# A change to a kernel

A Trainium2 kernel in Tile. Each change is traced through the code before it is run; then its result is given, and at the end why.

## The inputs

From the reference program:

~~~python
kernel_name = 'mk_conv_seq_d2_conv_nchw384_93e2cc'
def setup_inputs(seed: int = 0):
    np.random.seed(seed)
    _w = jnp.asarray
    def _rec_inputs():
        import jax
        import jax.numpy as jnp
        _gk = jax.random.key(seed)
        x = 7.572e-06 + 1 * jax.random.normal(jax.random.fold_in(_gk, 1), (32, 384, 28, 28), jnp.float32)
        return x
    x = _rec_inputs()
    def _L0_conv_setup():
        import jax, jax.numpy as jnp
        import numpy as np
        C = 384
        H = 4 * C
        EPS_LN = 1e-06
        EPS_GRN = 1e-06
        key = jax.random.key(seed)
        ks = jax.random.split(key, 8)
        x = jax.random.normal(ks[0], (32, C, 28, 28), dtype=jnp.float32)
        dw_w = jax.random.normal(ks[1], (C, 1, 7, 7), dtype=jnp.float32) * 0.02
        dw_b = jnp.zeros((C,), dtype=jnp.float32)
        ln_g = jnp.ones((C,), dtype=jnp.float32)
        ln_b = jnp.zeros((C,), dtype=jnp.float32)
        w1 = jax.random.normal(ks[2], (C, H), dtype=jnp.float32) * 0.02
        b1 = jnp.zeros((H,), dtype=jnp.float32)
        grn_g = jnp.zeros((H,), dtype=jnp.float32)
        grn_b = jnp.zeros((H,), dtype=jnp.float32)
        w2 = jax.random.normal(ks[3], (H, C), dtype=jnp.float32) * 0.02
        b2 = jnp.zeros((C,), dtype=jnp.float32)
        return {'x': x, 'dw_w': dw_w, 'dw_b': dw_b, 'ln_g': ln_g, 'ln_b': ln_b, 'w1': w1, 'b1': b1, 'grn_g': grn_g, 'grn_b': grn_b, 'w2': w2, 'b2': b2}
    _L0_conv_all = _L0_conv_setup()
    _L0_conv_in = {k: v for k, v in _L0_conv_all.items() if k in ('dw_w', 'dw_b', 'ln_g', 'ln_b', 'w1', 'b1', 'grn_g', 'grn_b', 'w2', 'b2', )}
    del _L0_conv_all
    def _L1_conv_setup():
        import jax, jax.numpy as jnp
        import numpy as np
        B, C, H, W_SP = (32, 384, 64, 64)
        R = 8
        STD = 0.02
        key = jax.random.key(seed)
        ks = jax.random.split(key, 6)
        return {'x': jax.random.normal(ks[0], (B, C, H, W_SP), dtype=jnp.float32), 'W1': jax.random.normal(ks[1], (R, C), dtype=jnp.float32) * STD, 'W2_1': jax.random.normal(ks[2], (R, C // R), dtype=jnp.float32) * STD, 'W2_2': jax.random.normal(ks[3], (R,), dtype=jnp.float32) * STD, 'W3': jax.random.normal(ks[4], (R, C), dtype=jnp.float32) * STD, 'Wfc': jax.random.normal(ks[5], (C, 3 * R), dtype=jnp.float32) * STD}
    _L1_conv_all = _L1_conv_setup()
    _L1_conv_in = {k: v for k, v in _L1_conv_all.items() if k in ('W1', 'W2_1', 'W2_2', 'W3', 'Wfc', )}
    del _L1_conv_all
    return {
        "x": x,
        "L0_conv_dw_w": _L0_conv_in["dw_w"],
        "L0_conv_dw_b": _L0_conv_in["dw_b"],
        "L0_conv_ln_g": _L0_conv_in["ln_g"],
        "L0_conv_ln_b": _L0_conv_in["ln_b"],
        "L0_conv_w1": _L0_conv_in["w1"],
        "L0_conv_b1": _L0_conv_in["b1"],
        "L0_conv_grn_g": _L0_conv_in["grn_g"],
        "L0_conv_grn_b": _L0_conv_in["grn_b"],
        "L0_conv_w2": _L0_conv_in["w2"],
        "L0_conv_b2": _L0_conv_in["b2"],
        "L1_conv_W1": _L1_conv_in["W1"],
        "L1_conv_W2_1": _L1_conv_in["W2_1"],
        "L1_conv_W2_2": _L1_conv_in["W2_2"],
        "L1_conv_W3": _L1_conv_in["W3"],
        "L1_conv_Wfc": _L1_conv_in["Wfc"],
    }
~~~

## The kernel

This version passes the check below.

~~~python
from contextlib import ExitStack
import concourse.bass as bass
import concourse.tile as tile
from concourse import mybir
from concourse.masks import make_identity
from concourse._compat import with_exitstack
F32 = mybir.dt.float32
AF = mybir.ActivationFunctionType
ALU = mybir.AluOpType
AX = mybir.AxisListType
P = 128
C = 384
CB = C // P
FF = 4 * C
FB = FF // P
HW = 28
NT = HW * HW
NH = NT // 2
RH = HW // 2
R = 8
EPS = 1e-6
RW = 4
NJ = HW // RW
PW = P // RW
XC = 32
TC = 8
YC = 16
NB = P // XC
REACH = 3 * PW
MW = P + 2 * REACH
FL = MW + P
NLAST = XC // YC
FORMS = (
    ("p", None, "2b", "1b", ALU.subtract),
    ("q", None, "1a", "1b", ALU.add),
    ("w", "1b", "0b", "1b", ALU.add),
    ("r", None, "q", "2b", ALU.subtract),
    ("s", None, "r", "2a", ALU.subtract),
    ("t", None, "0b", "q", ALU.add),
    ("u", None, "t", "0a", ALU.add),
    ("v", None, "u", "2a", ALU.subtract),
    ("x", "0a", "v", "w", ALU.subtract),
    ("z", "0b", "v", "2b", ALU.subtract),
)
EARLY = 7
SLOTS = 6
STEPS = (
    ("0b", "+10-11", "G", 1, "-0b+1b"),
    ("0a", "+00", "D", 1, "-1a+0a"),
    ("p", "-20+21", "B", 1, "-2b"),
    ("s", "-02", "E", 1, "+0a"),
    ("r", "+02-20+21", "B", 0, "+2a"),
    ("2a", "-02+20+22", "E", 0, "+2a"),
    ("1a", "+01+20-21", "B", 0, "+0a"),
    ("t", "+00+10-11", "C", 1, "+0b"),
    ("x", "+20", "A", 1, "+2a"),
    ("u", "-00-10-12", "C", 0, "-1a"),
    ("v", "-12-20", "A", 0, "+1a"),
    ("w", "-11+20", "F", 1, "+1a-1b"),
    ("z", "+12", "A", 0, "-1b"),
    ("q", "+00-01-02+10-11", "B", 0, "-0b"),
    ("2b", "+12+20-21-22", "A", 0, "-2b"),
)
NS = len(STEPS)
UPSTEPS = (
    ("x", "+20", "A", 1, (("A", "copy", "2a"),)),
    ("p", "+20-21", "B", 1, (("B", "copy", "2b"),)),
    ("s", "-02", "C", 1, (("C", "copy", "0a"),)),
    ("v", "-12-20", "A", 0, (("A", "sub", "2b"),)),
    ("r", "-02+20-21", "B", 0, (("B", "sub", "2a"),)),
    ("2a", "-02+20+22", "C", 0, (("C", "add", "2a"),)),
    ("w", "-11+20", "A", 0, (("A", "copy", "E"),)),
    ("1a", "-01-20+21", "B", 0, (("B", "rsub", "E"),)),
    ("z", "-12", "D", 1, (("D", "add", "2b"),)),
    ("0b", "-10+11", "A", 0, (("A", "copy", "1b"), ("D", "rsub", "1b"))),
    ("0a", "-00", "B", 0, (("B", "sub", "0a"),)),
    ("t", "+00+10-11", "H", 1, (("H", "add", "E"),)),
    ("q", "-00+01+02-10+11", "A", 0, (("A", "plus", "0b"),)),
    ("u", "+00+10+12", "B", 0, (("B", "minus", "1a"),)),
    ("2b", "-12-20+21+22", "F", 1, (("F", "add", "2b"),)),
)
KT = FB // 3
def terms(text):
    return [
        (1 if text[i] == "+" else -1, int(text[i + 1]), text[i + 2])
        for i in range(0, len(text), 3)
    ]
@with_exitstack
def convnext_gate_kernel(
    ctx: ExitStack,
    tc: tile.TileContext,
    x: bass.AP,
    dw_w: bass.AP,
    cvec: bass.AP,
    w1: bass.AP,
    fvec: bass.AP,
    w2: bass.AP,
    aw: bass.AP,
    w22: bass.AP,
    wfcT: bass.AP,
    out: bass.AP,
):
    nc = tc.nc
    B = x.shape[0]
    N = NJ * B
    const = ctx.enter_context(tc.tile_pool(name="const", bufs=1))
    dram = ctx.enter_context(tc.tile_pool(name="dram", bufs=1, space=bass.MemoryType.DRAM))
    smp = ctx.enter_context(tc.tile_pool(name="smp", bufs=3))
    pss = ctx.enter_context(tc.tile_pool(name="pss", bufs=1, space=bass.MemoryType.PSUM))
    def small(name):
        return pss.tile([P, 512], F32, tag="small", name=name)
    fs = [dram.tile([P, FL], F32, name=f"fs_{cb}") for cb in range(CB)]
    NY = C // YC
    yd = dram.tile([P, NY - NLAST, B, NJ * YC], F32, name="yd")
    u1d = dram.tile([KT, P, NS, P], F32, name="u1d")
    u2d = dram.tile([NS, P, KT * P], F32, name="u2d")
    yl = dram.tile([P, NLAST, B, NJ * YC], F32, name="yl")
    dww = const.tile([P, CB, 49], F32, name="dww")
    nc.sync.dma_start(dww, dw_w.rearrange("(cb p) t -> p cb t", p=P))
    ident = const.tile([P, P], F32, name="ident")
    make_identity(nc, ident)
    cv = const.tile([P, 5, CB], F32, name="cv")
    nc.sync.dma_start(cv, cvec.rearrange("v (cb p) -> p v cb", p=P))
    _, lng_t, lnb_t, b2_t, w21_t = (cv[:, i, :] for i in range(5))
    fv = const.tile([P, 3, FB], F32, name="fv")
    b1_t, gg_t, gb_t = (fv[:, i, :] for i in range(3))
    ones_f = const.tile([P, P], F32, name="ones_f")
    nc.gpsimd.memset(ones_f, 1.0 / FF)
    eps_t = const.tile([P, 1], F32, name="eps_t")
    nc.gpsimd.memset(eps_t, EPS)
    yip = ctx.enter_context(tc.tile_pool(name="yip", bufs=1))
    yis = {}
    with ExitStack() as one:
        tp = one.enter_context(tc.tile_pool(name="tp", bufs=1))
        xip = one.enter_context(tc.tile_pool(name="xip", bufs=4))
        xtp = one.enter_context(tc.tile_pool(name="xtp", bufs=2))
        ufp = one.enter_context(tc.tile_pool(name="ufp", bufs=2))
        ycp = one.enter_context(tc.tile_pool(name="ycp", bufs=2))
        psx = one.enter_context(tc.tile_pool(name="psx", bufs=3, space=bass.MemoryType.PSUM))
        psc = one.enter_context(tc.tile_pool(name="psc", bufs=4, space=bass.MemoryType.PSUM))
        dwb = tp.tile([P, C], F32, name="dwb")
        nc.sync.dma_start(dwb, cvec[0:1, :].broadcast_to([P, C]))
        w1s = tp.tile([P, CB, FF], F32, name="w1s")
        w2s = tp.tile([P, FB, C], F32, name="w2s")
        tab = tp.tile([P, CB, FL], F32, name="tab")
        nc.vector.memset(tab, 0.0)
        t0 = REACH + P - 1 - 3 * PW - 3
        for cb in range(CB):
            nc.vector.tensor_copy(
                tab[:, cb, t0 : t0 + 7 * PW].rearrange("p (y x) -> p y x", x=PW)[:, :, :7],
                dww[:, cb, :].rearrange("p (y x) -> p y x", x=7),
            )
            nc.sync.dma_start(fs[cb], tab[:, cb, :])
        NT2 = 3
        T0 = P - REACH
        tmat = [tp.tile([P, TC, T0 + MW], F32, name=f"tmat_{i}") for i in range(NT2)]
        for t in tmat:
            nc.gpsimd.memset(t[:, :, :T0], 0.0)
        NK = C // TC
        def load_t(s):
            base = fs[s * TC // P]
            c0 = s * TC % P
            nc.sync.dma_start(
                tmat[s % NT2][:, :, T0:],
                bass.AP(
                    tensor=base.tensor,
                    offset=base.offset + c0 * FL,
                    ap=[[1, P], [FL, TC], [1, MW]],
                ),
            )
        NPAD = 2
        xpad = [tp.tile([P, HW, PW], F32, name=f"xpad_{i}") for i in range(NPAD)]
        for t in xpad:
            nc.gpsimd.memset(t[:, :, HW:], 0.0)
        NX = C // XC
        NG = B // NB
        GT = NX * NG
        xis = {}
        def load_x(i):
            k, g = divmod(i, NG)
            t = xis[i] = xip.tile([P, NT], F32, tag="xi", name=f"xi_{i}")
            base = x[g * NB, k * XC : k * XC + 1, :]
            nc.sync.dma_start(
                t,
                bass.AP(
                    tensor=base.tensor,
                    offset=base.offset,
                    ap=[[NT, XC], [C * NT, NB], [1, NT]],
                ),
            )
        def pad_x(i):
            nc.gpsimd.tensor_copy(
                xpad[i % NPAD][:, :, :HW], xis.pop(i).rearrange("p (r w) -> p r w", w=HW)
            )
        def turn_x(i, h, xt):
            g = i % NG
            xv = xt.rearrange("p c (j b) -> p j c b", j=NJ)
            j0, j1 = 4 * h, min(NJ, 4 * h + 4)
            pt = psx.tile([P, 4, P], F32, tag="pt", name=f"pt_{i}_{h}")
            for j in range(j0, j1):
                nc.tensor.transpose(
                    pt[:, j - j0, :],
                    xpad[i % NPAD][:, j * RW : (j + 1) * RW, :].rearrange("p r w -> p (r w)"),
                    ident,
                )
            nc.vector.tensor_copy(
                xv[:, j0:j1, :, g * NB : (g + 1) * NB],
                pt[:, : j1 - j0, :].rearrange("p j (c q) -> p j c q", q=NB),
            )
        def new_xt(k):
            return xtp.tile([P, XC, N], F32, tag="xt", name=f"xt_{k}")
        w1v = w1s.rearrange("p k (t m c) -> p t k m c", m=3, c=P)
        w2v = w2s.rearrange("p (t k) (m c) -> p t k m c", k=3, m=CB)
        def form_w(name, wv, text, dst):
            t = ufp.tile([P, KT, P], F32, tag="uf", name=name)
            for n, (sg, m, k) in enumerate(terms(text)):
                blk = wv[:, :, int(k), m, :]
                if n == 0:
                    nc.gpsimd.tensor_scalar(t, blk, float(sg), None, ALU.mult)
                else:
                    nc.gpsimd.tensor_tensor(t, t, blk, ALU.add if sg > 0 else ALU.subtract)
            nc.sync.dma_start(dst, t)
        for s in range(2):
            load_t(s)
        for i in range(4):
            load_x(i)
        nc.sync.dma_start(w1s, w1.rearrange("(cb p) f -> p cb f", p=P))
        xt = new_xt(0)
        for i in range(NG):
            pad_x(i)
            if i + 4 < GT:
                load_x(i + 4)
            for h in range(2):
                turn_x(i, h, xt)
        nc.sync.dma_start(w2s, w2.rearrange("(fb p) c -> p fb c", p=P))
        nc.sync.dma_start(fv, fvec.rearrange("v (fb p) -> p v fb", p=P))
        SK = XC // TC
        GS = NG // SK
        for s in range(NK):
            k, si = divmod(s, SK)
            if s + 2 < NK:
                load_t(s + 2)
            if si == 0:
                xn = new_xt(k + 1) if k + 1 < NX else None
            if s % 2 == 0:
                kt = s // 2
                yc = ycp.tile([P, B, NJ, YC], F32, tag="yc", name=f"yc_{kt}")
            t = tmat[s % NT2]
            for c2 in range(TC // 2):
                pc = psc.tile([P, 2, 256], F32, tag="pc", name=f"pc_{s}_{c2}")
                for ci in range(2):
                    c = 2 * c2 + ci
                    xc = xt[:, si * TC + c, :]
                    nc.tensor.matmul(pc[:, ci, :N], t[:, c, P : 2 * P], xc, start=True, stop=False)
                    nc.tensor.matmul(
                        pc[:REACH, ci, : N - B], t[:, c, 2 * P :], xc[:, B:], start=False, stop=False
                    )
                    nc.tensor.matmul(
                        pc[:, ci, B:N], t[:, c, :P], xc[:, : N - B], start=False, stop=True
                    )
                cc = s * TC + 2 * c2
                cy = cc % YC
                if c2 % 2:
                    nc.vector.tensor_tensor(
                        yc[:, :, :, cy : cy + 2].rearrange("p b j c -> p c j b"),
                        pc[:, :, :N].rearrange("p c (j b) -> p c j b", j=NJ),
                        dwb[:, cc : cc + 2].unsqueeze(2).unsqueeze(3).to_broadcast([P, 2, NJ, B]),
                        ALU.add,
                    )
                else:
                    for ci in range(2):
                        nc.scalar.activation(
                            yc[:, :, :, cy + ci].rearrange("p b j -> p j b"),
                            pc[:, ci, :N].rearrange("p (j b) -> p j b", j=NJ),
                            AF.Identity,
                            bias=dwb[:, cc + ci : cc + ci + 1],
                            scale=1.0,
                        )
                if xn is not None:
                    g, h = divmod(si * (TC // 2) + c2, 2)
                    i = (k + 1) * NG + g
                    if h == 0:
                        pad_x(i)
                        if i + 4 < GT:
                            load_x(i + 4)
                    turn_x(i, h, xn)
            if s % 2:
                yv = yc.rearrange("p b j c -> p b (j c)")
                if kt < NY - NLAST:
                    nc.sync.dma_start(yd[:, kt], yv)
                else:
                    nc.sync.dma_start(yl[:, kt - (NY - NLAST)], yv)
                    nc.vector.tensor_copy(yis[0][:, kt], yc[:, 0])
                if kt == NY - NLAST - 1:
                    yi = yis[0] = yip.tile([P, NY, NJ, YC], F32, tag="yi", name="yi_0")
                    nc.sync.dma_start(
                        yi[:, : NY - NLAST].rearrange("p k j c -> p k (j c)"), yd[:, :, 0, :]
                    )
            if si == SK - 1:
                xt = xn
            i = s // 2 - 2
            if 0 <= i < NS:
                if s % 2 == 0:
                    form_w(f"u1_{i}", w1v, UPSTEPS[i][1], u1d[:, :, i, :].rearrange("t p c -> p t c"))
                else:
                    form_w(
                        f"u2_{i}", w2v, STEPS[i][1], u2d[i].rearrange("p (t c) -> p t c", c=P)
                    )
    xp = ctx.enter_context(tc.tile_pool(name="xp", bufs=2))
    ynp = ctx.enter_context(tc.tile_pool(name="ynp", bufs=3))
    accp = ctx.enter_context(tc.tile_pool(name="accp", bufs=1))
    yp = ctx.enter_context(tc.tile_pool(name="yp", bufs=2))
    dp = ctx.enter_context(tc.tile_pool(name="dp", bufs=SLOTS))
    up1 = ctx.enter_context(tc.tile_pool(name="up1", bufs=2))
    up2 = ctx.enter_context(tc.tile_pool(name="up2", bufs=6))
    tep = ctx.enter_context(tc.tile_pool(name="tep", bufs=2))
    junkp = ctx.enter_context(tc.tile_pool(name="junkp", bufs=1))
    psz = ctx.enter_context(tc.tile_pool(name="psz", bufs=7, space=bass.MemoryType.PSUM))
    def bank(name):
        return psz.tile([P, 512], F32, tag="pz", name=name)
    gate = const.tile([P, 3, CB, 3 * R], F32, name="gate")
    nc.vector.memset(gate, 0.0)
    awt = const.tile([P, 2, CB, R], F32, name="awt")
    nc.sync.dma_start(awt, aw.rearrange("v (cb p) r -> p v cb r", p=P))
    nc.vector.tensor_scalar(gate[:, 0, :, 0:R], awt[:, 0], 1.0 / NT, None, ALU.mult)
    nc.vector.tensor_copy(gate[:, 2, :, 2 * R : 3 * R], awt[:, 1])
    w22b = const.tile([P, R], F32, name="w22b")
    nc.sync.dma_start(w22b, w22.broadcast_to([P, R]))
    grp = const.tile([P, CB, R], F32, name="grp")
    for cb in range(CB):
        nc.vector.tensor_scalar(grp[:, cb, :], w22b, w21_t[:, cb : cb + 1], None, ALU.mult)
    G = C // R
    grp_a = const.tile([P, CB, R], F32, name="grp_a")
    nc.gpsimd.affine_select(
        out=grp_a, in_=grp, pattern=[[P, CB], [-G, R]], compare_op=ALU.is_ge,
        fill=0.0, base=0, channel_multiplier=1,
    )
    grp_b = const.tile([P, CB, R], F32, name="grp_b")
    nc.gpsimd.affine_select(
        out=grp_b, in_=grp_a, pattern=[[-P, CB], [G, R]], compare_op=ALU.is_ge,
        fill=0.0, base=G - 1, channel_multiplier=-1,
    )
    nc.vector.tensor_copy(gate[:, 1, :, R : 2 * R], grp_b)
    wfc = const.tile([3 * R, C], F32, name="wfc")
    nc.sync.dma_start(wfc, wfcT)
    x_tiles, yts, sts, accs, pts, feats = {}, {}, {}, {}, {}, {}
    ssqs, gscs, gates, ys, ops = {}, {}, {}, {}, {}
    def load_x(b):
        xt = x_tiles[b] = xp.tile([P, CB, NT], F32, tag="x", name=f"x_{b}")
        nc.sync.dma_start(xt, x[b].rearrange("(cb p) n -> p cb n", p=P))
    def load_y(b):
        yi = yis[b] = yip.tile([P, NY, NJ, YC], F32, tag="yi", name=f"yi_{b}")
        yk = yi.rearrange("p k j c -> p k (j c)")
        nc.sync.dma_start(yk[:, : NY - NLAST], yd[:, :, b, :])
        nc.sync.dma_start(yk[:, NY - NLAST :], yl[:, :, b, :])
    def stats(b):
        bs = smp.tile([P, NJ, 6], F32, tag="bs", name=f"bs_{b}")
        mv = sts[b] = smp.tile([P, NJ, 2], F32, tag="mv", name=f"mv_{b}")
        for j in range(NJ):
            nc.vector.bn_stats(bs[:, j, :], yis[b][:, :, j, :])
        for j in range(NJ):
            nc.vector.bn_aggr(mv[:, j, :], bs[:, j, :])
    def std(b):
        mv = sts[b]
        sd = smp.tile([P, NJ], F32, tag="sd", name=f"sd_{b}")
        nc.scalar.activation(sd, mv[:, :, 1], AF.Sqrt, bias=eps_t, scale=1.0)
        rstd = smp.tile([P, NJ], F32, tag="rstd", name=f"rstd_{b}")
        nc.vector.reciprocal(rstd, sd)
        nmr = smp.tile([P, NJ], F32, tag="nmr", name=f"nmr_{b}")
        nc.vector.scalar_tensor_tensor(nmr, mv[:, :, 0], -1.0, rstd, ALU.mult, ALU.mult)
        sts[b] = rstd, nmr
    def turn(b, j):
        rstd, nmr = sts[b]
        h = j // 4
        if j == 0:
            accs[b] = accp.tile([P, CB, NT], F32, tag="acc", name=f"acc_{b}")
        if j % 4 == 0:
            pts[b] = [bank(f"py_{b}_{h}_{cb}") for cb in range(CB)]
        yn = ynp.tile([P, C], F32, tag="yn", name=f"yn_{b}_{j}")
        nc.scalar.activation(
            yn.rearrange("p (k c) -> p k c", c=YC), yis[b][:, :, j, :],
            AF.Identity, bias=nmr[:, j : j + 1], scale=rstd[:, j : j + 1],
        )
        for cb in range(CB):
            nc.tensor.transpose(
                pts[b][cb][:, j % 4 * P : (j % 4 + 1) * P], yn[:, cb * P : (cb + 1) * P], ident
            )
        if j % 4 < 3 and j < NJ - 1:
            return
        for cb in range(CB):
            nc.scalar.activation(
                accs[b][:, cb, h * 4 * RW * HW : (j + 1) * RW * HW].rearrange(
                    "p (r w) -> p r w", w=HW
                ),
                pts[b][cb][:, : (j % 4 + 1) * P]
                .rearrange("p (j q) -> p j q", q=P)[:, :, ::-1]
                .rearrange("p j (r w) -> p j r w", w=PW)[:, :, :, :HW],
                AF.Identity,
                bias=lnb_t[:, cb : cb + 1],
                scale=lng_t[:, cb : cb + 1],
            )
    def forms_up(b):
        acc = accs.pop(b)
        o = feats[b] = {
            f"{k}{'ab'[h]}": acc[:, k, h * NH : (h + 1) * NH] for k in range(CB) for h in range(2)
        }
        af = accp.tile([P, len(FORMS) - 1, NH], F32, tag="af", name=f"af_{b}")
        n = 0
        for name, place, in0, in1, op in FORMS:
            if name == "w":
                d = o[place]
            else:
                d = af[:, n, :]
                n += 1
            nc.gpsimd.tensor_tensor(d, o[in0], o[in1], op)
            o[name] = d
    def run(hooks, key):
        for fn in hooks.get(key, ()):
            fn()
    def gelu(b, f):
        y = ys[b][:, f, :]
        nc.scalar.activation(y, y, AF.Gelu, bias=b1_t[:, f : f + 1], scale=1.0)
    def square(b, f):
        if f == 0:
            ssqs[b] = smp.tile([P, FB], F32, tag="ssq", name=f"ssq_{b}")
        junk = junkp.tile([P, NT], F32, tag="junk", name=f"junk_{b}_{f}")
        nc.scalar.activation(junk, ys[b][:, f, :], AF.Square, accum_out=ssqs[b][:, f : f + 1])
    def up(b):
        o = feats.pop(b)
        ym = ys[b] = yp.tile([P, FB, NT], F32, tag="y", name=f"y_{b}")
        for t in range(KT):
            wt = up1.tile([P, NS, P], F32, tag="u1", name=f"u1_{b}_{t}")
            nc.sync.dma_start(wt, u1d[t])
            banks = {}
            z = {
                f"{m}{'ab'[h]}": ym[:, 3 * t + m, h * NH : (h + 1) * NH]
                for m in range(3)
                for h in range(2)
            }
            z["E"] = tep.tile([P, NH], F32, tag="te", name=f"te_{b}_{t}")
            for i, (opnd, _, bk, first, acts) in enumerate(UPSTEPS):
                if first:
                    banks[bk] = bank(f"ph_{b}_{t}_{bk}")
                nc.tensor.matmul(
                    banks[bk][:, :NH], wt[:, i, :], o[opnd],
                    start=(first == 1), stop=True, skip_group_check=True,
                )
                for src, how, to in acts:
                    p, d = banks[src][:, :NH], z[to]
                    if how == "copy":
                        nc.scalar.activation(d, p, AF.Identity)
                    elif how == "add":
                        nc.vector.tensor_tensor(d, d, p, ALU.add)
                    elif how == "sub":
                        nc.vector.tensor_tensor(d, d, p, ALU.subtract)
                    elif how == "rsub":
                        nc.vector.tensor_tensor(d, p, d, ALU.subtract)
                    elif how == "plus":
                        nc.vector.tensor_tensor(d, p, z["E"], ALU.add)
                    else:
                        nc.vector.tensor_tensor(d, p, z["E"], ALU.subtract)
                if i in (3, 7, 11):
                    m = (i - 3) // 4
                    if t >= 1:
                        gelu(b, 3 * (t - 1) + m)
                    if t >= 2:
                        square(b, 3 * (t - 2) + m)
    def grn(b):
        ssq = ssqs.pop(b)
        gx = smp.tile([P, FB], F32, tag="gx", name=f"gx_{b}")
        nc.scalar.activation(gx, ssq, AF.Sqrt)
        gs = smp.tile([P, 1], F32, tag="gs", name=f"gs_{b}")
        nc.vector.tensor_reduce(gs, gx, AX.X, ALU.add)
        pg = small(f"pg_{b}")
        nc.tensor.matmul(pg[:, 0:1], ones_f, gs, start=True, stop=True)
        ge = smp.tile([P, 1], F32, tag="ge", name=f"ge_{b}")
        nc.vector.tensor_scalar(ge, pg[:, 0:1], EPS, None, ALU.add)
        gr = smp.tile([P, 1], F32, tag="gr", name=f"gr_{b}")
        nc.vector.reciprocal(gr, ge)
        gn = smp.tile([P, FB], F32, tag="gn", name=f"gn_{b}")
        nc.vector.scalar_tensor_tensor(gn, gx, gr, gg_t, ALU.mult, ALU.mult)
        gsc = gscs[b] = smp.tile([P, FB], F32, tag="gsc", name=f"gsc_{b}")
        nc.vector.tensor_scalar(gsc, gn, 1.0, None, ALU.add)
    def scale(b, f):
        y = ys[b][:, f, :]
        nc.scalar.activation(
            y, y, AF.Identity, bias=gb_t[:, f : f + 1], scale=gscs[b][:, f : f + 1]
        )
    def forms(b, n0, n1):
        yv = ys[b].rearrange("p (t k) n -> p t k n", k=3)
        if n0 == 0:
            o = ops[b] = {}
            for k in range(3):
                for h in range(2):
                    o[f"{k}{'ab'[h]}"] = yv[:, :, k, h * NH : (h + 1) * NH]
        o = ops[b]
        for name, place, in0, in1, op in FORMS[n0:n1]:
            if place is None:
                d = dp.tile([P, KT, NH], F32, tag="d", name=f"d_{name}_{b}")
            else:
                d = o[place]
            nc.gpsimd.tensor_tensor(d, o[in0], o[in1], op)
            o[name] = d
    def down(b, hooks):
        xt = x_tiles.pop(b)
        o = ops[b]
        st = smp.tile([P, 2, CB], F32, tag="st", name=f"st_{b}")
        sh = smp.tile([P, CB, 2], F32, tag="sh", name=f"sh_{b}")
        left = {}
        for step in STEPS:
            for _, m, h in terms(step[4]):
                left[m, h] = left.get((m, h), 0) + 1
        made = EARLY
        banks = {}
        for i, (opnd, _, bk, first, reads) in enumerate(STEPS):
            while opnd not in o:
                forms(b, made, made + 1)
                made += 1
            wt = up2.tile([P, KT, P], F32, tag="u2", name=f"u2_{b}_{i}")
            nc.sync.dma_start(wt.rearrange("p t c -> p (t c)"), u2d[i])
            if first:
                banks[bk] = bank(f"pz_{b}_{bk}")
            pz = banks[bk]
            for t in range(KT):
                nc.tensor.matmul(
                    pz[:, :NH],
                    wt[:, t, :],
                    o[opnd][:, t, :],
                    start=(first == 1 and t == 0),
                    stop=(t == KT - 1),
                    skip_group_check=True,
                )
            for sg, m, hn in terms(reads):
                h = "ab".index(hn)
                xh = xt[:, m, h * NH : (h + 1) * NH]
                op = ALU.add if sg > 0 else ALU.subtract
                left[m, hn] -= 1
                if left[m, hn]:
                    nc.vector.tensor_tensor(xh, xh, pz[:, :NH], op)
                    continue
                nc.vector.scalar_tensor_tensor(
                    xh, xh, b2_t[:, m : m + 1], pz[:, :NH], ALU.add, op,
                    accum_out=sh[:, m, h : h + 1],
                )
                if not left[m, "ab"[1 - h]]:
                    nc.vector.tensor_reduce(st[:, 0, m : m + 1], xt[:, m, :], AX.X, ALU.max)
                    nc.vector.tensor_reduce(st[:, 1, m : m + 1], xt[:, m, :], AX.X, ALU.min)
            run(hooks, i)
        ys.pop(b)
        ops.pop(b)
        gates[b] = xt, st, sh
    def gate_store(b):
        xt, st, sh = gates.pop(b)
        pa = small(f"pa_{b}")
        cols = [(0, cb, sh[:, cb, h : h + 1]) for cb in range(CB) for h in range(2)]
        cols += [(v, cb, st[:, v - 1, cb : cb + 1]) for v in (1, 2) for cb in range(CB)]
        for n, (v, cb, col) in enumerate(cols):
            nc.tensor.matmul(
                pa[: 3 * R, 0:1], gate[:, v, cb, :], col,
                start=(n == 0), stop=(n == len(cols) - 1),
            )
        comb = smp.tile([3 * R, 1], F32, tag="comb", name=f"comb_{b}")
        nc.vector.tensor_copy(comb, pa[: 3 * R, 0:1])
        pl = small(f"pl_{b}")
        for cb in range(CB):
            nc.tensor.matmul(
                pl[:, cb : cb + 1], wfc[:, cb * P : (cb + 1) * P], comb, start=True, stop=True
            )
        lg = smp.tile([P, CB], F32, tag="lg", name=f"lg_{b}")
        nc.vector.tensor_copy(lg, pl[:, :CB])
        for cb in range(CB):
            nc.scalar.activation(
                xt[:, cb, :], xt[:, cb, :], AF.Sigmoid, bias=lg[:, cb : cb + 1], scale=1.0
            )
        nc.scalar.dma_start(out[b].rearrange("(cb p) n -> p cb n", p=P), xt)
    def beside(b):
        hooks = {}
        def at(step, fn, *args):
            hooks.setdefault(step, []).append(lambda: fn(*args))
        n = b + 1
        if n < B:
            for m in range(3):
                at(0, gelu, n, FB - 3 + m)
        if b + 2 < B:
            for j in range(NJ):
                at((0, 0, 1, 1, 2, 2, 3)[j], turn, b + 2, j)
            at(3, forms_up, b + 2)
        if b + 3 < B:
            at(3, load_y, b + 3)
        if n < B:
            for i in range(6):
                at(4 + i // 2, square, n, FB - 6 + i)
        if b + 3 < B:
            at(8, stats, b + 3)
            at(8, std, b + 3)
        if n < B:
            at(8, grn, n)
        if b >= 1:
            at(9, gate_store, b - 1)
        if b >= 1 and n < B:
            at(9, load_x, n)
        if n < B:
            for f in range(FB):
                at(10 + f // 3, scale, n, f)
            at(NS - 1, forms, n, 0, EARLY)
        return hooks
    stats(0)
    std(0)
    for j in range(NJ):
        turn(0, j)
    forms_up(0)
    if B > 1:
        load_y(1)
        stats(1)
    up(0)
    for b in range(min(2, B)):
        load_x(b)
    for f in range(FB - 3, FB):
        gelu(0, f)
    if B > 1:
        std(1)
        for j in range(NJ):
            turn(1, j)
        forms_up(1)
    for f in range(FB - 6, FB):
        square(0, f)
    grn(0)
    for f in range(FB):
        scale(0, f)
    forms(0, 0, EARLY)
    if B > 2:
        load_y(2)
        stats(2)
        std(2)
    for b in range(B):
        if b + 1 < B:
            up(b + 1)
        down(b, beside(b))
    gate_store(B - 1)
def kernel(**inputs):
    import numpy as np
    import concourse.bacc as bacc
    from concourse.bass_utils import run_bass_kernel_spmd
    def arr(name):
        return np.asarray(inputs[name])
    x = arr("x")
    B = x.shape[0]
    L0, L1 = "L0_conv_", "L1_conv_"
    arrays = {
        "x": x.reshape(B, C, NT),
        "dw_w": arr(L0 + "dw_w").reshape(C, 49),
        "cvec": np.stack(
            [arr(L0 + n) for n in ("dw_b", "ln_g", "ln_b", "b2")] + [arr(L1 + "W2_1").reshape(C)]
        ),
        "w1": arr(L0 + "w1"),
        "fvec": np.stack([arr(L0 + n) for n in ("b1", "grn_g", "grn_b")]),
        "w2": arr(L0 + "w2"),
        "aw": np.stack([arr(L1 + "W1").T, arr(L1 + "W3").T]),
        "w22": arr(L1 + "W2_2").reshape(1, R),
        "wfcT": arr(L1 + "Wfc").T,
    }
    arrays = {f"in_{k}": np.ascontiguousarray(v) for k, v in arrays.items()}
    nc = bacc.Bacc("TRN2", target_bir_lowering=False, num_devices=1)
    args = [
        nc.dram_tensor(k, v.shape, mybir.dt.from_np(v.dtype), kind="ExternalInput").ap()
        for k, v in arrays.items()
    ]
    args.append(nc.dram_tensor("out_0", (B, C, NT), F32, kind="ExternalOutput").ap())
    with tile.TileContext(nc) as tc:
        convnext_gate_kernel(tc, *args)
    r = run_bass_kernel_spmd(nc, [arrays], core_ids=[0])
    return r.results[0]["out_0"].reshape(B, C, HW, HW)
~~~

## The check

Each version is built for the chip and then run in the instruction-level simulator with its race detector on. The run must end, and the outputs must be finite and agree with the reference within bounds. A version can fail by a data race, a semaphore race, a deadlock, NaN or inf, wrong values, a read of memory that it has not written, or a refusal by the build. The simulator fills memory that was never written with NaN and refuses most reads of bytes that still belong to an earlier tile. Tile gives a tile its slot at its first write; tiles of one tag take their slots in the order in which the code first writes them, while other ready work may be reordered; a deadlock over slots is found when the kernel is built. The race detector takes semaphore waits and drains, with what follows from them, as order. Queue order serves between TensorE's matmuls and transposes, except in the row-tile case below; on another engine it does not order a compute instruction's write after an earlier compute instruction's read, whatever the distance. It also counts as data races, when nothing orders them, two engines on one PSUM bank and 32-partition quadrant, reads included; two matmuls from different row tiles of one tiling mode into one bank and quadrant; and two Pool instructions in which different Q7 cores both read or both write the same 16 partitions, the cores being counted from each operand's start partition. A wait on an engine's compute instruction covers its earlier compute instructions. Most reads of SBUF or PSUM bytes last written under another tensor's name are refused, padding included.

## Change 1, to the kernel above

~~~diff
--- before.py
+++ after.py
@@ -245,6 +245,9 @@
             if s % 2 == 0:
                 kt = s // 2
                 yc = ycp.tile([P, B, NJ, YC], F32, tag="yc", name=f"yc_{kt}")
+            if s == NK - 2:
+                warm = smp.tile([P, 1], F32, tag="warm", name="warm", bufs=1)
+                nc.scalar.activation(warm, eps_t, AF.Sqrt)
             t = tmat[s % NT2]
             for c2 in range(TC // 2):
                 pc = psc.tile([P, 2, 256], F32, tag="pc", name=f"pc_{s}_{c2}")
@@ -289,13 +292,19 @@
                 if kt < NY - NLAST:
                     nc.sync.dma_start(yd[:, kt], yv)
                 else:
-                    nc.sync.dma_start(yl[:, kt - (NY - NLAST)], yv)
+                    i = kt - (NY - NLAST)
+                    for j in range(NJ):
+                        nc.vector.bn_stats(bs0[:, j, 1 + i, :], yc[:, 0, j, :])
                     nc.vector.tensor_copy(yis[0][:, kt], yc[:, 0])
+                    nc.sync.dma_start(yl[:, i], yv)
                 if kt == NY - NLAST - 1:
                     yi = yis[0] = yip.tile([P, NY, NJ, YC], F32, tag="yi", name="yi_0")
                     nc.sync.dma_start(
                         yi[:, : NY - NLAST].rearrange("p k j c -> p k (j c)"), yd[:, :, 0, :]
                     )
+                    bs0 = smp.tile([P, NJ, 1 + NLAST, 6], F32, tag="bs0", name="bs0", bufs=1)
+                    for j in range(NJ):
+                        nc.vector.bn_stats(bs0[:, j, 0, :], yi[:, : NY - NLAST, j, :])
             if si == SK - 1:
                 xt = xn
             i = s // 2 - 2
@@ -354,10 +363,13 @@
         nc.sync.dma_start(yk[:, : NY - NLAST], yd[:, :, b, :])
         nc.sync.dma_start(yk[:, NY - NLAST :], yl[:, :, b, :])
     def stats(b):
-        bs = smp.tile([P, NJ, 6], F32, tag="bs", name=f"bs_{b}")
         mv = sts[b] = smp.tile([P, NJ, 2], F32, tag="mv", name=f"mv_{b}")
-        for j in range(NJ):
-            nc.vector.bn_stats(bs[:, j, :], yis[b][:, :, j, :])
+        if b == 0:
+            bs = bs0.rearrange("p j i v -> p j (i v)")
+        else:
+            bs = smp.tile([P, NJ, 6], F32, tag="bs", name=f"bs_{b}")
+            for j in range(NJ):
+                nc.vector.bn_stats(bs[:, j, :], yis[b][:, :, j, :])
         for j in range(NJ):
             nc.vector.bn_aggr(mv[:, j, :], bs[:, j, :])
     def std(b):
@@ -369,17 +381,23 @@
         nmr = smp.tile([P, NJ], F32, tag="nmr", name=f"nmr_{b}")
         nc.vector.scalar_tensor_tensor(nmr, mv[:, :, 0], -1.0, rstd, ALU.mult, ALU.mult)
         sts[b] = rstd, nmr
-    def turn(b, j):
+    def affine(eng, out, in_, mul, add):
+        if eng is nc.vector:
+            eng.tensor_scalar(out, in_, mul, add, ALU.mult, ALU.add)
+        else:
+            eng.activation(out, in_, AF.Identity, bias=add, scale=mul)
+    def turn(b, j, norm=nc.scalar, evac=(nc.scalar,) * CB):
         rstd, nmr = sts[b]
         h = j // 4
         if j == 0:
-            accs[b] = accp.tile([P, CB, NT], F32, tag="acc", name=f"acc_{b}")
+            pool, tag = (xp, "x") if b == 1 else (accp, "acc")
+            accs[b] = pool.tile([P, CB, NT], F32, tag=tag, name=f"acc_{b}")
         if j % 4 == 0:
             pts[b] = [bank(f"py_{b}_{h}_{cb}") for cb in range(CB)]
         yn = ynp.tile([P, C], F32, tag="yn", name=f"yn_{b}_{j}")
-        nc.scalar.activation(
-            yn.rearrange("p (k c) -> p k c", c=YC), yis[b][:, :, j, :],
-            AF.Identity, bias=nmr[:, j : j + 1], scale=rstd[:, j : j + 1],
+        affine(
+            norm, yn.rearrange("p (k c) -> p k c", c=YC), yis[b][:, :, j, :],
+            rstd[:, j : j + 1], nmr[:, j : j + 1],
         )
         for cb in range(CB):
             nc.tensor.transpose(
@@ -388,31 +406,39 @@
         if j % 4 < 3 and j < NJ - 1:
             return
         for cb in range(CB):
-            nc.scalar.activation(
+            affine(
+                evac[cb],
                 accs[b][:, cb, h * 4 * RW * HW : (j + 1) * RW * HW].rearrange(
                     "p (r w) -> p r w", w=HW
                 ),
                 pts[b][cb][:, : (j % 4 + 1) * P]
                 .rearrange("p (j q) -> p j q", q=P)[:, :, ::-1]
                 .rearrange("p j (r w) -> p j r w", w=PW)[:, :, :, :HW],
-                AF.Identity,
-                bias=lnb_t[:, cb : cb + 1],
-                scale=lng_t[:, cb : cb + 1],
-            )
-    def forms_up(b):
+                lng_t[:, cb : cb + 1],
+                lnb_t[:, cb : cb + 1],
+            )
+    def forms_up(b, eng=nc.gpsimd):
         acc = accs.pop(b)
         o = feats[b] = {
             f"{k}{'ab'[h]}": acc[:, k, h * NH : (h + 1) * NH] for k in range(CB) for h in range(2)
         }
-        af = accp.tile([P, len(FORMS) - 1, NH], F32, tag="af", name=f"af_{b}")
+        ns = len(FORMS) - 1
+        if b == 1:
+            aft = [
+                dp.tile([P, KT, NH], F32, tag="d", name=f"af_{b}_{i}") for i in range(-(-ns // KT))
+            ]
+            af = [aft[n // KT][:, n % KT, :] for n in range(ns)]
+        else:
+            aft = accp.tile([P, ns, NH], F32, tag="af", name=f"af_{b}")
+            af = [aft[:, n, :] for n in range(ns)]
         n = 0
         for name, place, in0, in1, op in FORMS:
             if name == "w":
                 d = o[place]
             else:
-                d = af[:, n, :]
+                d = af[n]
                 n += 1
-            nc.gpsimd.tensor_tensor(d, o[in0], o[in1], op)
+            eng.tensor_tensor(d, o[in0], o[in1], op)
             o[name] = d
     def run(hooks, key):
         for fn in hooks.get(key, ()):
@@ -425,7 +451,7 @@
             ssqs[b] = smp.tile([P, FB], F32, tag="ssq", name=f"ssq_{b}")
         junk = junkp.tile([P, NT], F32, tag="junk", name=f"junk_{b}_{f}")
         nc.scalar.activation(junk, ys[b][:, f, :], AF.Square, accum_out=ssqs[b][:, f : f + 1])
-    def up(b):
+    def up(b, hooks, squares=True):
         o = feats.pop(b)
         ym = ys[b] = yp.tile([P, FB, NT], F32, tag="y", name=f"y_{b}")
         for t in range(KT):
@@ -463,8 +489,9 @@
                     m = (i - 3) // 4
                     if t >= 1:
                         gelu(b, 3 * (t - 1) + m)
-                    if t >= 2:
+                    if t >= 2 and squares:
                         square(b, 3 * (t - 2) + m)
+                run(hooks, (t, i))
     def grn(b):
         ssq = ssqs.pop(b)
         gx = smp.tile([P, FB], F32, tag="gx", name=f"gx_{b}")
@@ -481,11 +508,9 @@
         nc.vector.scalar_tensor_tensor(gn, gx, gr, gg_t, ALU.mult, ALU.mult)
         gsc = gscs[b] = smp.tile([P, FB], F32, tag="gsc", name=f"gsc_{b}")
         nc.vector.tensor_scalar(gsc, gn, 1.0, None, ALU.add)
-    def scale(b, f):
+    def scale(b, f, eng=nc.scalar):
         y = ys[b][:, f, :]
-        nc.scalar.activation(
-            y, y, AF.Identity, bias=gb_t[:, f : f + 1], scale=gscs[b][:, f : f + 1]
-        )
+        affine(eng, y, y, gscs[b][:, f : f + 1], gb_t[:, f : f + 1])
     def forms(b, n0, n1):
         yv = ys[b].rearrange("p (t k) n -> p t k n", k=3)
         if n0 == 0:
@@ -551,6 +576,7 @@
         gates[b] = xt, st, sh
     def gate_store(b):
         xt, st, sh = gates.pop(b)
+        ov = out[b].rearrange("(cb p) n -> p cb n", p=P)
         pa = small(f"pa_{b}")
         cols = [(0, cb, sh[:, cb, h : h + 1]) for cb in range(CB) for h in range(2)]
         cols += [(v, cb, st[:, v - 1, cb : cb + 1]) for v in (1, 2) for cb in range(CB)]
@@ -572,12 +598,16 @@
             nc.scalar.activation(
                 xt[:, cb, :], xt[:, cb, :], AF.Sigmoid, bias=lg[:, cb : cb + 1], scale=1.0
             )
-        nc.scalar.dma_start(out[b].rearrange("(cb p) n -> p cb n", p=P), xt)
+            if b == B - 1:
+                nc.sync.dma_start(ov[:, cb, :], xt[:, cb, :])
+        if b < B - 1:
+            nc.scalar.dma_start(ov, xt)
     def beside(b):
         hooks = {}
         def at(step, fn, *args):
             hooks.setdefault(step, []).append(lambda: fn(*args))
         n = b + 1
+        last = n == B - 1
         if n < B:
             for m in range(3):
                 at(0, gelu, n, FB - 3 + m)
@@ -588,53 +618,70 @@
         if b + 3 < B:
             at(3, load_y, b + 3)
         if n < B:
-            for i in range(6):
-                at(4 + i // 2, square, n, FB - 6 + i)
+            f0 = 0 if b == 0 else FB - 6
+            for i in range(f0, FB):
+                at((i - f0) // 3 if last else 4 + (i - f0) // (2 if b else 4), square, n, i)
         if b + 3 < B:
             at(8, stats, b + 3)
             at(8, std, b + 3)
         if n < B:
-            at(8, grn, n)
-        if b >= 1:
+            at(2 if last else 8, grn, n)
+        if b >= 1 and not last:
             at(9, gate_store, b - 1)
-        if b >= 1 and n < B:
-            at(9, load_x, n)
+        if n < B:
+            at(9 if b else 0, load_x, n)
         if n < B:
             for f in range(FB):
-                at(10 + f // 3, scale, n, f)
-            at(NS - 1, forms, n, 0, EARLY)
+                at((2 if last else 10) + f // 3, scale, n, f)
+            at(6 if last else NS - 1, forms, n, 0, EARLY)
+        if b >= 1 and last:
+            at(7, gate_store, b - 1)
         return hooks
+    def start_hooks():
+        h0, h1 = {}, {}
+        def at(h, t, i, fn, *args):
+            h.setdefault((t, i), []).append(lambda: fn(*args))
+        V, A = nc.vector, nc.scalar
+        if B > 1:
+            at(h0, 0, 8, stats, 1)
+            at(h0, 0, 8, std, 1)
+            for j in range(NJ):
+                at(h0, 1, 1 + 2 * j, turn, 1, j, V)
+            at(h0, 1, NS - 1, forms_up, 1)
+        if B > 2:
+            at(h0, 2, 6, load_y, 2)
+        for m in range(3):
+            at(h1, 0, 1 + 2 * m, gelu, 0, FB - 3 + m)
+        for i in range(6):
+            at(h1, i // 5, (8, 10, 11, 12, 13, 0)[i], square, 0, FB - 6 + i)
+        if B > 2:
+            at(h1, 0, 5, stats, 2)
+        at(h1, 1, 1, grn, 0)
+        if B > 2:
+            at(h1, 1, 1, std, 2)
+        for f in range(FB):
+            at(h1, 1 + (6 + f) // 12, (6 + f) % 12, scale, 0, f, A if f % 2 else V)
+        at(h1, 2, 8, forms, 0, 0, EARLY)
+        return h0, h1
+    h0, h1 = start_hooks()
     stats(0)
     std(0)
     for j in range(NJ):
-        turn(0, j)
-    forms_up(0)
+        turn(0, j, (nc.scalar, nc.vector)[j % 2], (nc.scalar, nc.vector, nc.scalar))
+    forms_up(0, nc.vector)
     if B > 1:
         load_y(1)
-        stats(1)
-    up(0)
-    for b in range(min(2, B)):
-        load_x(b)
-    for f in range(FB - 3, FB):
-        gelu(0, f)
+    up(0, h0)
+    load_x(0)
     if B > 1:
-        std(1)
-        for j in range(NJ):
-            turn(1, j)
-        forms_up(1)
-    for f in range(FB - 6, FB):
-        square(0, f)
-    grn(0)
-    for f in range(FB):
-        scale(0, f)
-    forms(0, 0, EARLY)
-    if B > 2:
-        load_y(2)
-        stats(2)
-        std(2)
+        up(1, h1, squares=False)
+    else:
+        for fs in h1.values():
+            for fn in fs:
+                fn()
     for b in range(B):
-        if b + 1 < B:
-            up(b + 1)
+        if b >= 1 and b + 1 < B:
+            up(b + 1, {})
         down(b, beside(b))
     gate_store(B - 1)
 def kernel(**inputs):
~~~

### Trace

1. The diff, hunk by hunk.
   - Main loop: `warm` (smp, own tag) takes a Sqrt of `eps_t` at s = 46.
   - Tail of the loop: `bs0` [P, 7, 3, 6] takes partial `bn_stats`; the `yl` store moves after the copy into `yis[0]`.
   - `stats(0)` aggregates `bs0`; the other images keep `bs`.
   - `affine` sends work to VectorE or ScalarE; `turn` gains engines; `acc_1` moves to pool xp, tag "x".
   - `forms_up` gains an engine; for b = 1 its results go into three dp tiles, tag "d".
   - `up` gains hooks and `squares`; `scale` gains an engine.
   - `gate_store(31)` stores per block on sync.
   - `beside`: different steps for b = 0 and for `last` (b = 30), among them `at(6 if last else NS - 1, forms, n, 0, EARLY)`.
   - `start_hooks` weaves the start of images 1 and 2, and the end of image 0, into `up(0)` and `up(1)`.

2. `bs0`. At s = 43, kt = 21, the `yi_0` DMA is issued, then `bs0[:, j, 0, :]` is written for j = 0..6 from 22 blocks × 16 = 352 values. At kt = 22 and 23, i = 0 and 1 fill entries 1 and 2 from `yc[:, 0, j, :]`, 16 values each. All 18 values per j are written before `bn_aggr` in `stats(0)`. Are counts 352, 16, 16 weighted? Six values per `bn_stats` suit a count, mean and spread for each of two halves; the Trainium skill does not say, and nothing printed contradicts weighting. The reused `i` is reassigned by `i = s // 2 - 2` before `form_w` uses it.

3. `affine` on VectorE. Scalars are [P, 1] F32 pairs of one dtype, which the Trainium skill's VectorE page allows. The `evac` input is one PSUM tensor, as [P, 4, 4, 28] for h = 0, into an SBUF output of 448 elements; the ScalarE form used the same pair of views. Whether `tensor_scalar` compares the dims of the views is not shown. Each `cb` has its own bank, so VectorE on cb = 1 and ScalarE on cb = 0, 2 do not meet in a bank.

4. Tag "x", two slots. First writes run `acc_1`, `x_0`, `x_1`, `x_2`, … Does `x_1` wait for something later? `load_x(1)` is hooked at step 0 of `down(0)`; it needs `acc_1`, whose last readers are the matmuls of `up(1)`, all earlier. `x_2` at step 9 of `down(1)` needs `x_0`, freed by `gate_store(0)` hooked just before. In b = 30, `gate_store(29)` runs at step 7 and `load_x(31)` at step 9, which frees the slot in time.

5. Image 0's end inside `up(1)`. Gelus 9..11 come at (0,1), (0,3), (0,5); squares 6..10 at (0,8), (0,10)..(0,13), square 11 at (1,0), `grn(0)` at (1,1). Scales f = 0..5 fall at (1,6)..(1,11), f = 6..11 at (2,0)..(2,5), then forms at (2,8). The data order holds. For `up(1)`, `squares=False`, and step 0 of `down(0)` on takes over: all 12 squares at steps 4, 5, 6, `grn(1)` at step 8.

6. Tag "d", six slots, at the start. `af_1_0..2` hold three slots (9 forms, 4 to a tile). `forms(0, 0, 7)` at (2,8) makes p, q, w in place, r, s, t, u: six tiles. d_p, d_q, d_r take the three free slots; d_s must await the end of `up(1)`'s reads of `af_1`, which lie later in the code. Can `up(1)` finish? Its remaining work is TensorE, VectorE, ScalarE and sync DMAs; none needs the Pool forms of image 0. The release comes, and the waiting writes follow. No cycle here.

7. Tag "d" at b = 30, where `last` holds. At the start of `down(30)` the six slots hold p, q, r, s, t, u of image 30. Their readers:
   - p: the matmuls of step 2.
   - s: step 3.
   - r: step 4, and the form of s, already done.
   - t: step 7, and the form of u, already done.
   - u: step 9, and `("v", None, "u", "2a", ALU.subtract)`.
   - q: step 13, and the forms of r and t, already done.
   `made = EARLY` = 7, so v, x and z are made only under `while opnd not in o`. The first operand missing is "x" at step 8; then v (index 7, a new "d" tile) and x are formed.

8. The hook at step 6 runs `forms(31, 0, 7)` before step 8 traces `d_v_30`. Hence the order of first writes under "d" is d_p_31, d_q_31, d_r_31, d_s_31, d_t_31, d_u_31, d_v_30.
   - d_p_31, d_q_31, d_r_31: take the slots of p, s, r of image 30, free after step 4.
   - d_s_31: takes the slot of t_30 once step 7's matmuls end; they need only `wt`, a bank and t_30.
   - d_t_31: needs u_30 or q_30 to go.

9. Can u_30 be released? Its readers include the form v_30, which writes `d_v_30`, a tile seventh in that order, behind d_t_31 and d_u_31. It cannot be written until they have slots. Can q_30 be released? Its matmul is step 13, in TensorE order behind step 8, whose operand x = v − w needs v_30. Both candidates depend on v_30, which depends on d_t_31 having a slot. No other holder of "d" exists: `af_1` ended with `up(1)`.

10. Could reordering save it? Other ready work may pass, but tiles of one tag keep code order at first write, so v_30 may not jump ahead of d_t_31. In the ordinary iterations forms of n sit at step 14, after z was made at step 12 and after step 13's and 14's matmuls, so there v_b precedes the next image's tiles. Only the `last` branch inverts the order. With B = 32 it is reached for certain.

11. The rest, briefly. Gelus of 31 at step 0, squares 6..8 at step 0 and 9..11 at step 1, `grn(31)` at 2, scales at 2..5: ordered before the forms. PSUM tag "pz": in `up(0)`, t = 1, A, B, three `py` banks and C make 6 of 7, and `py` is drained at i = 7 before D at i = 8.

12. Weighing: the bn weighting and the view dims rest on unseen behaviour. The cycle of steps 8 and 9 follows from printed lines and the slot order, on every schedule, and would be found at the build as a slot deadlock. The forecast is deadlock.

Verdict before the run: it deadlocks (chance of passing: 7 in 100).

### Result

The version deadlocked.

~~~text
DeadlockException: Deadlock detected!
Tile u2_31_1_18461 (needed by I-18462, InstDMACopy from kernel.py::545) is waiting for a slot of tag 'u2' of pool 'up2' (bufs=6); all of that tag's slots are held by u2_30_10_18406, u2_30_11_18413, u2_30_12_18423, u2_30_14_18441, u2_30_8_18389, u2_31_0_18452.
Tile d_u_31_18351 (needed by I-18352, InstTensorTensor from kernel.py::527) is waiting for a slot of tag 'd' of pool 'dp' (bufs=6); all of that tag's slots are held by d_p_31_18340, d_q_31_18342, d_r_31_18345, d_s_31_18347, d_t_31_18349, d_u_30_18057.
If the tiles on a line above must be live at the same time, raise bufs= for their tag or give some of them another tag.
  line 716, in kernel: with tile.TileContext(nc) as tc:
~~~

## Trying a fix

Steps 8 to 10 found this cycle. The tag 'd' line shows d_u_31 waiting on d_u_30, which v_30 must still read, while d_v_30 queues behind d_u_31; the 'u2' wait follows. With tag "d" and its six slots kept and `forms(31, 0, 7)` in one hook, the repair must trace v_30 and z_30 before forms(31); step 12's hook is the first after both.

~~~diff
--- before.py
+++ after.py
@@ -634,5 +634,5 @@
             for f in range(FB):
                 at((2 if last else 10) + f // 3, scale, n, f)
-            at(6 if last else NS - 1, forms, n, 0, EARLY)
+            at(12 if last else NS - 1, forms, n, 0, EARLY)
         if b >= 1 and last:
             at(7, gate_store, b - 1)
~~~

d_v_30 now precedes all tiles of image 31 in tag "d" and takes a slot of p, r or s. The six later tiles need the other two of those, then t, u, v and q, whose remaining readers, z_30 included, need no Pool form of image 31. Scales still precede the forms and slot counts stay unchanged. The remaining risk is a race or wrong value elsewhere that the refused build hid, such as the uneven bn_stats counts; it weighs little. Chance of passing: 87 in 100.

The patched version passed the check.

The run confirms that with `forms(31, 0, 7)` traced after `d_v_30` the build ends and the check passes; the patched version was not run on a chip. The patch cures the fault and gives up part of the early start, step 6 becoming 12, still before 14. "must trace v_30 and z_30" is false for z_30 as to slots: it is written in place at "0b". Step 8 was not run.

## Why change 1 failed

The rule that decides the case is the stated slot order: tiles of one tag are first written in code order, so a tile that waits holds back the next one, even where the later one's write would free the slot.

Step 9 needs one change. q_30's slot did come free, so five "d" tiles of image 31 found slots and the sixth waited. The one reader that u_30 had left was the form `("v", None, "u", "2a", ALU.subtract)`. The cycle therefore closes through u_30 alone.

Before the change the forms of the next image were traced at `NS - 1` in every iteration, when v of the current image had its slot and x and z were made.

On a chip. The build stops while the instructions are being ordered, so no program exists and nothing reaches a chip.

The trace in hindsight. Steps 7 and 8, and step 9 as far as u_30 goes, decided it.

Step 9 is false in "in TensorE order behind step 8": the lists of held slots have neither `d_q_30` nor the weights of step 13, while `u2_31_0`, a later tile of tag "u2", holds a slot, so that matmul was ordered ahead; bank "B" does not depend on x. "Both candidates depend on v_30, which depends on d_t_31 having a slot" is false for the same reason: only u_30 does, `d_t_31` holds a slot, and the tile waiting is `d_u_31`. Step 12's "The cycle of steps 8 and 9 follows from printed lines" falls with it as far as q_30 goes; the deadlock through u_30 alone does follow on every schedule.

The patched version keeps the lines of steps 2, 3, 4, 5 and 6, so the doubts on `bn_aggr`, the views and the start's slots are settled as far as the check goes.

To carry over. When a change moves the next image's tile writes earlier under a shared tag, list all first writes of that tag in code order, and check that no tile stands ahead of one whose write must come before any slot still left to the first can be released.
